# A change to a kernel

A Trainium2 kernel in raw Bass. Each change is traced through the code before it is run; then its result is given, and at the end why.

## The inputs

From the reference program:

~~~python
kernel_name = 'mk_flamingo_gated_d2_seqx_r8_74b1d4'
~~~

The reference program's inputs, by name, type and shape:

~~~text
x: float32 [4, 256, 256]
itok_BxS_13_99985: int32 [4, 256]
ctx_2048: float32 [4, 256, 256]
g_xattn: float32 [2]
g_ffn: float32 [2]
L0_ffn_w_gate: float32 [1024, 256]
L0_ffn_w_up: float32 [1024, 256]
L0_ffn_w_down: float32 [256, 1024]
L1_xattn_Wq: float32 [256, 2048]
L1_xattn_Wk: float32 [256, 2048]
L1_xattn_Wv: float32 [256, 2048]
L1_xattn_Wo: float32 [2048, 256]
L1_ffn_gate_w: float32 [32, 256]
L1_ffn_gate_bias: float32 [32]
L1_ffn_fc1_w: float32 [128, 256]
L1_ffn_fc2_w: float32 [256, 128]
L1_ffn_w1: float32 [32, 128, 128]
L1_ffn_w2: float32 [32, 128, 128]
L1_ffn_shared_up_w: float32 [512, 256]
L1_ffn_shared_down_w: float32 [256, 512]
~~~

## The kernel

This version passes the check below. Parts that the changes do not touch are left out, as marked.

~~~python
import concourse.bass as bass
from concourse import mybir
from contextlib import ExitStack
def flamingo_two_layer_kernel(nc, x, ids, ctx_t, g_xattn, g_ffn, w_gate_t, w_up_t, w_down_t,
                              w_qk, w_v, w_o, gate_w_t, gate_bias, fc1_t, fc2_t, w1_t, w2_t,
                              shared_up_t, shared_down_t, consts, cw_scratch, out, batches):
    F32, F32R, BF16, I32 = mybir.dt.float32, mybir.dt.float32r, mybir.dt.bfloat16, mybir.dt.int32
    ALU, ACT, AX = mybir.AluOpType, mybir.ActivationFunctionType, mybir.AxisListType
    P = 128
    T, D = x.shape
    NB = batches
    S = T // NB
    NT = T // P
    DC = D // P
    NG = 2
    GN = NT // NG
    GT = T // NG
    INTER = w_gate_t.shape[1]
    IC = INTER // P
    NH = w_qk.shape[0]
    E = gate_w_t.shape[1]
    NGRP, TOPG, TOPK = 4, 2, 8
    EG = E // NGRP
    SI = shared_up_t.shape[1]
    SC = SI // P
    LN_EPS, Q_EPS = 1e-5, 1e-5
    ROUTED_SCALE = 2.5
    TOK_PER_EXPERT = 12500 // NB
    ROUND = 12582912.0
    RSQRT_GUESS = float(0x5F3759DF - 2**31)
    QK_SCALE = float(P) ** -0.5
    W_COUNT = float(INTER * D)
    ctx = ExitStack()
    with ctx:
        def sb(name, shape, dt=F32, where=None):
            return (where or ctx).enter_context(nc.sbuf_tensor(name, shape, dt))
        def sem(name):
            return ctx.enter_context(nc.semaphore(name))
# ... lines 39 to 142 left out
        before = sb("before", [P, NGRP, NGRP], F32, region)
# ... lines 144 to 166 left out
        ps = ctx.enter_context(nc.psum_tensor("ps", [P, 8, 512], F32))
# ... lines 168 to 186 left out
        y0_filled, y0_taken = sem("y0_filled"), sem("y0_taken")
        wsum_done, wtot_filled, wscale_done, w_ternary = (
            sem("wsum_done"), sem("wtot_filled"), sem("wscale_done"), sem("w_ternary"))
        q1_ready, q1T_filled, q1T_done = sem("q1_ready"), sem("q1T_filled"), sem("q1T_done")
        had_copied = sem("had_copied")
        gate_filled, up0_filled, silu_done, inner_done = sem("gate_filled"), sem("up0_filled"), sem("silu_done"), sem("inner_done")
        fly_step, fly_done = sem("fly_step"), sem("fly_done")
        scales_ready = sem("scales_ready")
        fT_filled, fT_hi_done, fT_done = sem("fT_filled"), sem("fT_hi_done"), sem("fT_done")
        had_filled, s2_ready, q2_done, q2_clipped = sem("had_filled"), sem("s2_ready"), sem("q2_done"), sem("q2_clipped")
        q2T_filled, q2T_done, y1_filled, y1_taken = sem("q2T_filled"), sem("q2T_done"), sem("y1_filled"), sem("y1_taken")
        small_split = sem("small_split")
        qk_split, wv_split, wo_split = sem("qk_split"), sem("wv_split"), sem("wo_split")
        unit_filled, hi_done, lo_done = sem("unit_filled"), sem("hi_done"), sem("lo_done")
        max_done, exp_done, rsum_done, probs_done = sem("max_done"), sem("exp_done"), sem("rsum_done"), sem("probs_done")
        y2_filled, y2_taken = sem("y2_filled"), sem("y2_taken")
        su_hi_done, su_split = sem("su_hi_done"), sem("su_split")
        logit_filled, sc_done = sem("logit_filled"), sem("sc_done")
        xl_filled, xl_hi_done, xl_done = sem("xl_filled"), sem("xl_hi_done"), sem("xl_done")
        su_filled, su_relu, su_taken = sem("su_filled"), sem("su_relu"), sem("su_taken")
        y3_filled, y3_taken = sem("y3_filled"), sem("y3_taken")
        cw_ready, cwT_filled, cwT_done = sem("cw_ready"), sem("cwT_filled"), sem("cwT_done")
        w1_split = sem("w1_split")
        up_filled, relu_done, wa_done, e_z_done, down_done = (
            sem("up_filled"), sem("relu_done"), sem("wa_done"), sem("e_z_done"), sem("down_done"))
        yl_done, y4_filled, y4_taken = sem("yl_done"), sem("y4_filled"), sem("y4_taken")
        block = ctx.enter_context(nc.Block())
        STEP = ["S0", "S1", "Y0", "S2", "K0", "S3", "K1", "T0", "Y1", "T1", "V0", "T2",
                "Q0", "Q1", "T3", "O0", "V1", "O1"]
        RING = [u for u in STEP if u[0] != "Y"]
        BANK = {u: p % 4 for p, u in enumerate(RING)}
        RING0 = ["K0", "K1", "S0", "S1", "V0", "V1", "Z0", "T0", "T1", "S2", "S3", "Q0", "T2", "Q1", "T3", "O0", "O1"]
        BANK0 = {u: p % 4 for p, u in enumerate(RING0)}
        FIRST = ["K0", "K1", "V0", "V1", "V2", "V3", "Q0"]
        BEFORE_1 = len(FIRST) + len(RING0) - len(RING)
        LOOPED = NH // 4 * 4 - 4
        SPLITS = sum(u[0] != "S" for u in RING)
        def ring_of(i):
            if i == 0:
                return RING0
            if i == NH - 1:
                return [u for u in RING if u[0] not in "QKV"]
            return [u for u in RING if u[0] != "V"] if i == NH - 2 else RING
        def splits_of(i):
            return [u for u in ring_of(i) if u[0] != "S"]
        def filled(i, u, at=None):
            if at == NH - 1:
                return BEFORE_1 + len(RING) * (NH - 2) + len(ring_of(NH - 2)) + ring_of(at).index(u) + 1
            return i * len(RING) + ((BEFORE_1 if at != 0 else len(FIRST)) + ring_of(at).index(u) + 1)
        def split(i, u, at=None):
            if at == NH - 1:
                return BEFORE_1 + SPLITS * (NH - 2) + len(splits_of(NH - 2)) + splits_of(at).index(u) + 1
            return i * SPLITS + ((BEFORE_1 if at != 0 else len(FIRST)) + splits_of(at).index(u) + 1)
        def place(u, j):
            if u == "Z0":
                return "Q1", 0
            if u[0] == "V":
                return "V" + str(2 * (j % 2) + int(u[1])), 1 - j // 2
            return u, 1 - j % 2 if u[0] in "QK" else j % 2
        def split_before(i, u, at=None):
            if at == NH - 1:
                return split(NH - 2, u, NH - 2)
            if at == 1:
                return split(0, u, 0)
            return i * SPLITS + (split(0, u) - SPLITS)
        STAGES = [("G", 0), ("U", 0), ("C", 3), ("H", 2), ("F", 1), ("D", 3)]
        AFTER = {0: [("A", 0)], 1: [("A", 1)], 2: [("A", 2)], NT: [("N", 0)], NT + 1: [("A", 3), ("X", 0)],
                 NT + 2: [("X", 1), ("N", 1)]}
        STARTS = [["K0"], ["K1"], ["S0", "S1", "V0", "V1"]]
        REST = RING0[sum(len(us) for us in STARTS):]
        FFN = [("Q", 0)]
        for i in range(NT + 2):
            if i == GN - 1:
                FFN.append(("Q", 1))
            FFN += [(u, i - behind) for u, behind in STAGES if 0 <= i - behind < NT]
            FFN += AFTER.get(i, [])
        FFN += [("C", NT - 1), ("X", 1), ("D", NT - 1), ("X", 2), ("N", 1)]
        PAIRS = [4, 2, 6, 0]
        pair_of, user_before = {}, {}
        on_pair = [u for u in FFN if u[0] not in "DX"]
        for k, u in enumerate(on_pair):
            pair_of[u] = PAIRS[k % 4]
            user_before[u] = on_pair[k - 4] if k >= 4 else None
        XL_BANK = [3, 0]
        Y3_BANK = [0, 1, 3, 0]
        Y0_PAIR = [6, 0, 2, 6, 0, 2, 6, 0]
        pair_of["N", 1], user_before["N", 1] = pair_of["H", NT - 1], ("H", NT - 1)
        FIRST_OF = [(0, 1), (2, 3), (4, 5), (6,)]
        first_bank = {m: pair_of["A", n] + m % 2 for n, ms in enumerate(FIRST_OF) for m in ms}
        @block.sync
        def _(sp):
            sp.dma_start(xr[:, 0:GN, :], x[0:GT, :].rearrange("(n p) d -> p n d", p=P)).then_inc(ld_x[0], 16)
            sp.dma_start(cst[:, :, :], consts).then_inc(ld_const, 16)
            sp.dma_start(cT_raw[:, :, :], ctx_t.rearrange("(c p) n -> p c n", p=P)).then_inc(ld_ctx, 16)
            sp.dma_start(xr[:, GN:NT, :], x[GT:T, :].rearrange("(n p) d -> p n d", p=P)).then_inc(ld_x[1], 16)
            sp.dma_start(ids_row[:, :], ids.rearrange("(a t) -> a t", a=1).broadcast_to([P, T])).then_inc(ld_ids, 16)
            sp.dma_start(ids_col[:, :], ids.rearrange("(n p) -> p n", p=P),
                         allow_slow_non_contiguous=True).then_inc(ld_ids, 16)
            sp.dma_start(gl[:, 0:2], g_xattn.rearrange("(a t) -> a t", a=1).broadcast_to([P, 2])).then_inc(ld_gates, 16)
            sp.dma_start(gl[:, 2:4], g_ffn.rearrange("(a t) -> a t", a=1).broadcast_to([P, 2])).then_inc(ld_gates, 16)
            for i, (w, c) in enumerate(((w_gate_t, DC), (w_up_t, DC), (w_down_t, IC))):
                sp.dma_start(wraw[i][:, :].rearrange("p (c n) -> p c n", c=c),
                             w.rearrange("(c p) n -> p c n", p=P)).then_inc(ld_w[i], 16)
            for i in range(2):
                sp.dma_start(wqk_raw[i][:, :, :, :], w_qk[i]).then_inc(ld_qk[i], 16)
                sp.dma_start(wv_raw[i][:, :, :], w_v[i]).then_inc(ld_wv[i], 16)
                sp.dma_start(wo_raw[i][:, :], w_o[i]).then_inc(ld_wo[i], 16)
            sp.dma_start(fc1_raw[:, :, :], fc1_t.rearrange("(c p) n -> p c n", p=P)).then_inc(ld_small, 16)
            sp.dma_start(gw_raw[:, :, :], gate_w_t.rearrange("(c p) n -> p c n", p=P)).then_inc(ld_small, 16)
            sp.dma_start(fc2[:, :], fc2_t).then_inc(ld_small, 16)
            sp.dma_start(gbias[:, :], gate_bias.rearrange("(a t) -> a t", a=1).broadcast_to([P, E])).then_inc(ld_small, 16)
            def reload(i, j, pair):
                b = j % 2
                sp.wait_ge(qk_split, i + 1)
                sp.dma_start(wqk_raw[b][:, :, :, :], w_qk[i + 2]).then_inc(ld_qk[b], 16)
                if pair is not None:
                    sp.wait_ge(wv_split, pair + 1)
                    sp.dma_start(wv_raw[j // 2][:, :, :], w_v[pair + 2]).then_inc(ld_wv[j // 2], 16)
                sp.wait_ge(wo_split, i + 1)
                sp.dma_start(wo_raw[b][:, :], w_o[i + 2]).then_inc(ld_wo[b], 16)
            with sp.Fori(0, LOOPED // 4) as i:
                for j in range(4):
                    reload(i * 4 + j, j, None if j % 2 else i * 2 + j // 2)
            for j in range(2):
                reload(LOOPED + j, j, None)
            sp.wait_ge(y2_filled, 4)
            sp.dma_start(su_raw[:, :, :], shared_up_t.rearrange("(c p) n -> p c n", p=P)).then_inc(ld_shared, 16)
            sp.dma_start(sd[:, :, :], shared_down_t.rearrange("(c p) n -> p c n", p=P)).then_inc(ld_shared, 16)
            for i in range(2):
                sp.dma_start(w1_raw[i][:, :, :], w1_t[2 * i:2 * i + 2].rearrange("e p n -> p e n")).then_inc(ld_w1[i], 16)
                sp.dma_start(w2[i][:, :, :], w2_t[2 * i:2 * i + 2].rearrange("e p n -> p e n")).then_inc(ld_w2[i], 16)
            sp.wait_ge(cwT_done, 1)
            for n in range(NT):
                sp.dma_start(cw_scratch[:, n * P:(n + 1) * P],
                             cwT[(n % GN) * E:(n % GN + 1) * E, (n // GN) * P:(n // GN + 1) * P]).then_inc(cw_stored, 16)
            sp.wait_ge(cw_stored, 16 * NT)
            for j in range(4):
                sp.dma_start(cw_row[j][:, :], cw_scratch[j:j + 1, :].broadcast_to([P, T])).then_inc(ld_cw[j], 16)
            with sp.Fori(0, E // 4 - 1) as i:
                for b in range(2):
                    sp.wait_ge(w1_split, i * 2 + b + 1)
                    sp.dma_start(w1_raw[b][:, :, :], w1_t[bass.ds(i * 4 + (2 * b + 4), 2)].rearrange("e p n -> p e n")).then_inc(ld_w1[b], 16)
                    for j in (2 * b, 2 * b + 1):
                        sp.wait_ge(wa_done, i * 4 + j + 1)
                        sp.dma_start(cw_row[j][:, :], cw_scratch[bass.ds(i * 4 + (j + 4), 1), :].broadcast_to([P, T])).then_inc(ld_cw[j], 16)
                    sp.wait_ge(down_done, i * 4 + 2 * b + 2)
                    sp.dma_start(w2[b][:, :, :], w2_t[bass.ds(i * 4 + (2 * b + 4), 2)].rearrange("e p n -> p e n")).then_inc(ld_w2[b], 16)
            for g in range(NG):
                sp.wait_ge(y4_taken, GN * (g + 1))
                sp.dma_start(out[g * GT:(g + 1) * GT, :].rearrange("(n p) d -> p n d", p=P),
                             xr[:, g * GN:(g + 1) * GN, :]).then_inc(out_stored, 16)
            sp.wait_ge(out_stored, 16 * NG)
# ... lines 339 to 341 left out
            def own(ins):
                steps[0] += 1
                ins.then_inc(pool_step, 1)
                pool.wait_ge(pool_step, steps[0])
            nc.gpsimd.memset(ones[:, :], 1.0).then_inc(set_up, 1)
            nc.gpsimd.memset(zeros[:, :].bitcast(F32), 0.0).then_inc(set_up, 1)
            def high(dst, src):
                return nc.gpsimd.tensor_tensor(dst, src, zeros[:, 0:1].bitcast(F32).to_broadcast([P, src.shape[1]]), ALU.add)
# ... lines 350 to 353 left out
            def first_weights():
                for b in range(2):
                    pool.wait_ge(ld_qk[b], 16)
                    own(nc.gpsimd.tensor_copy(wqk_hi[b][:, :, :, :], wqk_raw[b][:, :, :, :]))
                    nc.gpsimd.tensor_tensor(wqk_lo[b][:, :, :, :], wqk_raw[b][:, :, :, :],
                                            wqk_hi[b][:, :, :, :].bitcast(F32), ALU.subtract).then_inc(qk_split, 1)
                pool.wait_ge(ld_wv[0], 16)
                own(nc.gpsimd.tensor_copy(wv_hi[:, :, :], wv_raw[0][:, :, :]))
                nc.gpsimd.tensor_tensor(wv_lo[:, :, :], wv_raw[0][:, :, :], wv_hi[:, :, :].bitcast(F32), ALU.subtract).then_inc(wv_split, 1)
# ... lines 363 to 387 left out
            def attend(i):
                for b in range(NB):
                    pool.wait_ge(rsum_done, i * NB + b + 1)
                    nc.gpsimd.tensor_tensor(probs[:, b, :, :], probs[:, b, :, :],
                                            rsum[:, b, :].unsqueeze(2).to_broadcast([P, 2, S]), ALU.mult).then_inc(probs_done, 1)
            def split_weights(par, load, qk, count):
                if qk:
                    pool.wait_ge(ld_qk[par], load + 32)
                    high(wqk_hi[par][:, :, :, :].rearrange("p w c n -> p (w c n)"), wqk_raw[par][:, :, :, :].rearrange("p w c n -> p (w c n)")).then_inc(pool_step, 1)
                pool.wait_ge(ld_wo[par], load + 16)
                high(wo_hi[par][:, :], wo_raw[par][:, :]).then_inc(pool_step, 1)
                pool.wait_ge(pool_step, count)
                if qk:
                    nc.gpsimd.tensor_tensor(wqk_lo[par][:, :, :, :], wqk_raw[par][:, :, :, :],
                                            wqk_hi[par][:, :, :, :].bitcast(F32), ALU.subtract).then_inc(qk_split, 1)
                nc.gpsimd.tensor_tensor(wo_lo[par][:, :], wo_raw[par][:, :], wo_hi[par][:, :].bitcast(F32),
                                        ALU.subtract).then_inc(wo_split, 1)
            def split_values(b, load, read, count):
                pool.wait_ge(ld_wv[b], load)
                pool.wait_ge(unit_filled, read)
                high(wv_hi[:, :, :].rearrange("p c n -> p (c n)"), wv_raw[b][:, :, :].rearrange("p c n -> p (c n)")).then_inc(pool_step, 1)
                pool.wait_ge(pool_step, count)
                nc.gpsimd.tensor_tensor(wv_lo[:, :, :], wv_raw[b][:, :, :], wv_hi[:, :, :].bitcast(F32), ALU.subtract).then_inc(wv_split, 1)
# ... lines 411 to 433 left out
            def split_w1(b, landed, count):
                pool.wait_ge(ld_w1[b], landed)
                high(w1_hi[b][:, :, :].rearrange("p e n -> p (e n)"), w1_raw[b][:, :, :].rearrange("p e n -> p (e n)")).then_inc(pool_step, 1)
                pool.wait_ge(pool_step, count)
                nc.gpsimd.tensor_tensor(w1_lo[b][:, :, :], w1_raw[b][:, :, :], w1_hi[b][:, :, :].bitcast(F32),
                                        ALU.subtract).then_inc(w1_split, 1)
# ... lines 440 to 447 left out
        def _(act):
            def norm_hi(k, g, bank):
                act.wait_ge(hT_filled, k * NG + g + 1)
                nc.scalar.activation(hT_hi[:, :, g * GT:(g + 1) * GT], ps[:, bank:bank + 2, :], ACT.Copy).then_inc(hT_hi_done, 1)
            act.wait_ge(ld_ctx, 16)
            nc.scalar.activation(cT_hi[:, :, :], cT_raw[:, :, :], ACT.Copy).then_inc(ctx_hi_done, 1)
            norm_hi(0, 0, 0)
            def sum_weight(i):
                act.wait_ge(ld_w[i], 16)
                return nc.scalar.activation(wq8[i][:, :], wraw[i][:, :], ACT.Abs, accum_out=wsum[:, i:i + 1])
            def first_expert(g):
                act.wait_ge(a_filled, NB * g + 1)
                nc.scalar.activation(a_sel[:, g, :, :], ps[:, 2:4, :], ACT.Copy).then_inc(a_first_copied, 1)
# ... lines 461 to 477 left out
            def tokens_back(g):
                act.wait_ge(q1T_filled, g + 1)
                b = pair_of["Q", g]
                nc.scalar.activation(qT[:, g, :, :], ps[:, b:b + 2, :], ACT.Copy, bias=-ROUND).then_inc(q1T_done, 1)
            def unit_dst(kind, half, par):
                if kind == "Q":
                    return qT_hi[par][:, half * GT:(half + 1) * GT], QK_SCALE
                if kind == "K":
                    return kT_hi[par][:, half * GT:(half + 1) * GT], 1.0
                if kind == "V":
                    return v_hi[par][:, 2 * half:2 * half + 2, :, :].rearrange("p n a d -> p (n a d)"), 1.0
                if kind == "T":
                    return pT_hi[:, half, :, :], 1.0
                return oT_hi[:, half * GT:(half + 1) * GT], 1.0
            def high_part(u, bank, par, at):
                act.wait_ge(unit_filled, at)
                dst, scale = unit_dst(u[0], int(u[1]), par)
                nc.scalar.activation(dst, ps[:, bank, :], ACT.Copy, scale=scale).then_inc(hi_done, 1)
            def attend(i, j, at=None, units=None):
                bank = BANK if at != 0 else BANK0
                for u in units or ring_of(at):
                    if u[0] == "S":
                        b = int(u[1])
                        act.wait_ge(max_done, i * NB + b + 1)
                        for t in range(2):
                            last = nc.scalar.activation(probs[:, b, t, :], ps[:, bank[u], t * S:(t + 1) * S], ACT.Exp,
                                                        bias=nmax[:, b, t:t + 1], accum_out=esum[:, b, t:t + 1])
                        last.then_inc(exp_done, 1)
                    else:
                        name, slot = place(u, j)
                        high_part(name, bank[u], slot, filled(i, u, at))
            tokens_back(0)
            for i in range(NT + 3):
                if i < NT:
                    act.wait_ge(gate_filled, i + 1)
                    b = pair_of["G", i]
                    nc.scalar.activation(inner[:, i % 2, :], ps[:, b:b + 2, :], ACT.Silu, scale=c_gate[:, i:i + 1])\
                        .then_inc(silu_done, 1)
                if i == GN - 1:
                    tokens_back(1)
                if 0 <= i - 3 < NT:
                    act.wait_ge(q2T_filled, i - 2)
                    b = pair_of["C", i - 3]
                    nc.scalar.activation(q2T[:, :, :], ps[:, b:b + 2, :], ACT.Copy, bias=-ROUND).then_inc(q2T_done, 1)
                if 0 <= i - 1 < NT:
                    act.wait_ge(fT_filled, i)
                    b = pair_of["F", i - 1]
                    nc.scalar.activation(fT_hi[:, :, :], ps[:, b:b + 2, :], ACT.Copy).then_inc(fT_hi_done, 1)
                if 0 <= i - 2 < NT:
                    act.wait_ge(s2_ready, i - 1)
                    b = pair_of["H", i - 2]
                    nc.scalar.activation(q2[:, :], ps[:, b:b + 2, :], ACT.Copy,
                                         scale=am2[:, i % 2, 2:3], bias=ROUND).then_inc(q2_done, 1)
                for u, n in AFTER.get(i, []):
                    if u == "N":
                        if n == 1:
                            attend(0, 0, 0, ["V0", "V1"])
                        norm_hi(1, n, pair_of["N", n])
                    elif u == "X":
                        attend(0, 0, 0, STARTS[n])
                    else:
                        for m in FIRST_OF[n]:
                            high_part(FIRST[m], first_bank[m], 0, m + 1)
            attend(0, 0, 0, ["S0", "S1"] + REST)
# ... lines 542 to 563 left out
            def expert(e, j, first):
                act.wait_ge(up_filled, e + (j + 1))
                if not (first and j < 2):
                    act.wait_ge(e_z_done, e + (j - 1))
                nc.scalar.activation(e_relu[j % 2][:, :], ps[:, 4 + 2 * (j % 2):6 + 2 * (j % 2), :], ACT.Relu).then_inc(relu_done, 1)
# ... lines 569 to 576 left out
        def _(dve):
            steps = [0]
            V = nc.vector
            def own(ins):
                steps[0] += 1
                ins.then_inc(dve_step, 1)
                dve.wait_ge(dve_step, steps[0])
            def stats(n):
                return V.bn_stats(st[:, n, :], xr[:, n, :])
            def factors(t0, t1):
                for n in range(t0, t1):
                    last = V.bn_aggr(mv[:, n, :], st[:, n, :])
                own(last)
                v, y, t = ln_v[:, t0:t1], ln_y[:, t0:t1], ln_t[:, t0:t1]
                own(V.tensor_scalar(v, mv[:, t0:t1, 1], LN_EPS, None, ALU.add))
                own(V.tensor_scalar(ln_i[:, t0:t1], v.bitcast(I32), 1, None, ALU.logical_shift_right))
                own(V.tensor_scalar(y.bitcast(I32), ln_i[:, t0:t1], -1.0, RSQRT_GUESS, ALU.mult, ALU.add))
                for _ in range(3):
                    own(V.scalar_tensor_tensor(t, y, 0.5, y, ALU.mult, ALU.mult))
                    own(V.tensor_tensor(t, t, v, ALU.mult))
                    own(V.scalar_tensor_tensor(y, t, 1.5, y, ALU.subtract, ALU.mult))
            def scaled(g):
                for n in range(g * GN, (g + 1) * GN):
                    last = V.tensor_scalar(h[:, n, :], xr[:, n, :], mv[:, n, 0:1], ln_y[:, n:n + 1], ALU.subtract, ALU.mult)
                return last
            def norm(g, counted=0):
                for n in range(g * GN + counted, (g + 1) * GN):
                    last = stats(n)
                own(last)
                factors(g * GN, (g + 1) * GN)
                return scaled(g)
            def norm_lo(k, g, bank):
                dve.wait_ge(hT_hi_done, k * NG + g + 1)
                s = slice(g * GT, (g + 1) * GT)
                V.tensor_tensor(hT_lo[:, :, s], ps[:, bank:bank + 2, :], hT_hi[:, :, s].bitcast(F32), ALU.subtract).then_inc(hT_done, 1)
            dve.wait_ge(ld_x[0], 16)
            norm(0).then_inc(h_ready, 1)
# ... lines 614 to 626 left out
            def gates_and_means():
                dve.wait_ge(tanh_done, 1)
                own(V.tensor_scalar(tgm[:, :, :], tgm[:, :, :], tg[:, 0:1], None, ALU.mult))
                dve.wait_ge(wtot_filled, 1)
                own(V.tensor_scalar(wmean[:, :], ps[:, 7, 0:3], 1.0 / W_COUNT, Q_EPS, ALU.mult, ALU.max))
                V.tensor_scalar(fdown[:, :], wmean[:, 2:3], tg[:, 2:3], 1.0 / 128.0, ALU.mult, ALU.mult)
                V.reciprocal(wscale[:, :], wmean[:, :]).then_inc(wscale_done, 1)
# ... lines 634 to 653 left out
            def add_experts(tiles, counted=None):
                before = {}
                for e in range(NB):
                    for n in tiles:
# ... lines 658 to 667 left out
                        else:
                            ins.then_inc(y0_taken, 1)
                    if e == 0 and counted is not None:
                        dve.wait_ge(y0_taken, counted + 1)
                        stats(counted)
            def quantise(g):
# ... lines 674 to 687 left out
                V.tensor_scalar(c_gate[:, s], am_c[:, s], wmean[:, 0:1], None, ALU.mult).then_inc(scales_ready, 1)
            def low_part(u, bank, par, at):
                dve.wait_ge(hi_done, at)
                kind, half = u[0], int(u[1])
                s, n = slice(half * GT, (half + 1) * GT), slice(2 * half, 2 * half + 2)
                src = ps[:, bank, :]
                if kind == "Q":
                    ins = V.scalar_tensor_tensor(qT_lo[par][:, s], src, QK_SCALE, qT_hi[par][:, s].bitcast(F32),
                                                 ALU.mult, ALU.subtract)
                elif kind == "K":
                    ins = V.tensor_tensor(kT_lo[par][:, s], src, kT_hi[par][:, s].bitcast(F32), ALU.subtract)
                elif kind == "V":
                    ins = V.tensor_tensor(v_lo[par][:, n, :, :].rearrange("p n a d -> p (n a d)"), src,
                                          v_hi[par][:, n, :, :].rearrange("p n a d -> p (n a d)").bitcast(F32), ALU.subtract)
                elif kind == "T":
                    ins = V.tensor_tensor(pT_lo[:, half, :, :].rearrange("p c q -> p (c q)"), src,
                                          pT_hi[:, half, :, :].rearrange("p c q -> p (c q)").bitcast(F32), ALU.subtract)
                else:
                    ins = V.tensor_tensor(oT_lo[:, s], src, oT_hi[:, s].bitcast(F32), ALU.subtract)
                ins.then_inc(lo_done, 1)
            def take_max(i, u, bank, at=None):
                dve.wait_ge(unit_filled, filled(i, u, at))
                V.tensor_reduce(nmax[:, int(u[1]), :], ps[:, bank, :].rearrange("p (t k) -> p t k", t=2), AX.X, ALU.max,
                                negate=True).then_inc(max_done, 1)
            def invert_sum(i, b):
                dve.wait_ge(exp_done, i * NB + b + 1)
                V.reciprocal(rsum[:, b, :], esum[:, b, :]).then_inc(rsum_done, 1)
            def attend(i, j, at=None):
                units = ring_of(at)
                for u in [v for v in units if v[0] == "S"] + [v for v in units if v[0] != "S"]:
                    if u[0] == "S":
                        take_max(i, u, BANK[u], at)
                    else:
                        name, slot = place(u, j)
                        low_part(name, BANK[u], slot, split(i, u, at))
                    for b in {"S1": [0], "S2": [1, 2], "K0": [3], "T0": [] if "K0" in units else [3]}.get(u, []):
                        invert_sum(i, b)
            def attend_first(units):
                for u in units:
                    if u[0] == "r":
                        invert_sum(0, int(u[1]))
                    elif u[0] == "S":
                        take_max(0, u, BANK0[u], 0)
                    else:
                        name, slot = place(u, 0)
                        low_part(name, BANK0[u], slot, split(0, u, 0))
# ... lines 734 to 742 left out
            for i in range(NT + 3):
# ... lines 744 to 748 left out
                if i < NT:
                    b = pair_of["U", i]
                    dve.wait_ge(silu_done, i + 1)
                    dve.wait_ge(up0_filled, i + 1)
# ... lines 753 to 758 left out
                if 0 <= i - 2 < NT:
                    n = i - 2
                    b, a = pair_of["H", n], am2[:, n % 2, :]
                    dve.wait_ge(had_filled, n + 1)
                    own(V.tensor_reduce(a[:, 0:1], ps[:, b:b + 2, :], AX.XY, ALU.max, apply_absolute_value=True))
# ... lines 764 to 767 left out
                if 0 <= i - 3 < NT:
                    n = i - 3
                    dve.wait_ge(y1_filled, n + 1)
                    dve.wait_ge(dve_step, steps[0])
                    V.scalar_tensor_tensor(xr[:, n, :], ps[:, pair_of["C", n], 0:D], am2[:, n % 2, 3:4], xr[:, n, :],
                                           ALU.mult, ALU.add).then_inc(y1_taken, 1)
                if 0 <= i - 1 < NT:
                    n = i - 1
                    b = pair_of["F", n]
                    dve.wait_ge(fT_hi_done, n + 1)
                    V.tensor_tensor(fT_lo[:, :, :].rearrange("p c t -> p (c t)"), ps[:, b:b + 2, :].rearrange("p a n -> p (a n)"),
                                    fT_hi[:, :, :].rearrange("p c t -> p (c t)").bitcast(F32), ALU.subtract).then_inc(fT_done, 1)
                if 0 <= i - 2 < NT:
                    dve.wait_ge(q2_done, i - 1)
                    V.tensor_scalar(q2[:, :], q2[:, :], ROUND + 127.0, ROUND - 128.0, ALU.min, ALU.max).then_inc(q2_clipped, 1)
                if 0 <= i - 3 < NT:
                    dve.wait_ge(y1_taken, i - 2)
                    last = stats(i - 3)
                if i == NT + 2:
                    own(last)
                    factors(GN, NT)
                    scaled(1).then_inc(h_ready, 1)
                for u, n in AFTER.get(i, []):
                    if u == "N":
                        if n == 1:
                            attend_first(["S0", "V0", "V1"])
                        norm_lo(1, n, pair_of["N", n])
                    elif u == "X":
                        if n == 0:
                            attend_first(["K0"])
                    else:
                        for m in FIRST_OF[n]:
                            low_part(FIRST[m], first_bank[m], 0, m + 1)
            attend_first(["S1", "r0", "r1", "Z0", "T0", "T1", "S2", "S3", "r2", "Q0", "r3"] + REST[REST.index("T2"):])
# ... lines 802 to 866 left out
            def expert(e, j, landed, first):
                up = ps[:, 4 + 2 * (j % 2):6 + 2 * (j % 2), :].rearrange("p b t -> p (b t)")
                dve.wait_ge(relu_done, e + (j + 1))
                dve.wait_ge(ld_cw[j], landed)
                V.scalar_tensor_tensor(e_wa[j % 2][:, :], up, 0.0, cw_row[j][:, :], ALU.max, ALU.mult).then_inc(wa_done, 1)
                dve.wait_ge(wa_done, e + (j + 1))
                if not (first and j < 2):
                    dve.wait_ge(down_done, e + (j - 1))
                V.tensor_tensor(e_z[j % 2][:, :], e_wa[j % 2][:, :], e_relu[j % 2][:, :], ALU.mult).then_inc(e_z_done, 1)
            for j in range(4):
                expert(0, j, 16, True)
            with dve.Fori(1, E // 4) as i:
                for j in range(4):
                    expert(i * 4, j, i * 16 + 16, False)
            dve.wait_ge(y3_taken, NT)
            for n in range(NT):
                dve.wait_ge(y4_filled, n // 2 + 1)
                V.scalar_tensor_tensor(xr[:, n, :], ps[:, 4 + n // 2, (n % 2) * D:(n % 2 + 1) * D], tg[:, 3:4], xr[:, n, :],
                                       ALU.mult, ALU.add).then_inc(y4_taken, 1)
        @block.tensor
        def _(pe):
            mm = nc.tensor.matmul
            def product(dst, lhs, rhs, first=True, last=True, check=True):
                (l_hi, l_lo), (r_hi, r_lo) = lhs, rhs
                kw = {} if check else {"skip_group_check": True}
                mm(dst, l_lo, r_hi, start=first, stop=False, **kw)
                mm(dst, l_hi, r_lo, start=False, stop=False, **kw)
                return mm(dst, l_hi, r_hi, start=False, stop=last, **kw)
            def both(hi, lo, *at):
                return hi[at], lo[at]
            A = slice(None)
            def transpose_norm(k, g, bank):
                pe.wait_ge(h_ready, k * NG + g + 1)
                for c in range(DC):
                    for j in range(GN):
                        last = nc.tensor.transpose(ps[:, bank + c, j * P:(j + 1) * P], h[:, g * GN + j, c * P:(c + 1) * P], ident)
                last.then_inc(hT_filled, 1)
            def unit(u, bank, par, j=0):
                kind, half = u[0], int(u[1])
                dst = ps[:, bank, :]
                s = slice(half * GT, (half + 1) * GT)
                if kind in "QK":
                    w = "QK".index(kind)
                    src = (hT_hi, hT_lo) if kind == "Q" else (cT_hi, cT_lo)
                    for c in range(DC):
                        last = product(dst, both(wqk_hi[par], wqk_lo[par], A, w, c, A), both(*src, A, c, s), c == 0, c == DC - 1)
                elif kind == "V":
                    for n in range(2):
                        t = half * 2 + n
                        for c in range(DC):
                            last = product(dst[:, n * 2 * P:(n + 1) * 2 * P], both(cT_hi, cT_lo, A, c, slice(t * P, (t + 1) * P)),
                                           both(wv_hi, wv_lo, A, c, A), c == 0, c == DC - 1)
                elif kind == "S":
                    for t in range(2):
                        q0 = half * S + t * P
                        last = product(dst[:, t * S:(t + 1) * S], both(qT_hi[par], qT_lo[par], A, slice(q0, q0 + P)),
                                       both(kT_hi[par], kT_lo[par], A, slice(half * S, (half + 1) * S)))
                elif kind == "T":
                    for k in range(2):
                        for t in range(2):
                            last = nc.tensor.transpose(dst[:, k * S + t * P:k * S + (t + 1) * P],
                                                       probs[:, half, t, k * P:(k + 1) * P], ident)
                else:
                    pair = j // 2
                    for b in (2 * half, 2 * half + 1):
                        for k in range(2):
                            last = product(dst[:, (b % 2) * S:(b % 2 + 1) * S], both(v_hi[pair], v_lo[pair], A, 2 * b + k, par, A),
                                           both(pT_hi, pT_lo, A, b, k, A), k == 0, k == 1)
                last.then_inc(unit_filled, 1)
            w_gate = wq8[0][:, :].rearrange("p (c n) -> p c n", c=DC)
            w_up = wq8[1][:, :].rearrange("p (c n) -> p c n", c=DC)
            w_down = wq8[2][:, :].rearrange("p (c n) -> p c n", c=IC)
            freed = {"Q": q1T_done, "G": silu_done, "U": inner_done, "C": y1_taken, "H": q2_done, "F": fT_done,
                     "A": lo_done, "N": hT_done}
            def fill(u, n):
                if u != "D":
                    b, user = pair_of[u, n], user_before[u, n]
                    if user:
                        done = user[1] + 1
                        if user[0] == "A":
                            done = FIRST_OF[user[1]][-1] + 1
                        elif user[0] == "N":
                            done += NG
                        pe.wait_ge(freed[user[0]], done)
                    else:
                        pe.wait_ge(a_taken, (NB - 1) * NG)
                        if b in Y0_PAIR:
                            pe.wait_ge(y0_taken, NT - Y0_PAIR[::-1].index(b))
                if u == "Q":
                    pe.wait_ge(q1_ready, n + 1)
                    for c in range(DC):
                        for j in range(GN):
                            last = nc.tensor.transpose(ps[:, b + c, j * P:(j + 1) * P], qtok[:, j, c * P:(c + 1) * P], ident)
                    last.then_inc(q1T_filled, 1)
                elif u in "GU":
                    pe.wait_ge(q1T_done, n // GN + 1)
                    pe.wait_ge(scales_ready, n // GN + 1)
                    pe.wait_ge(w_ternary, 1 if u == "G" else 2)
                    w = w_gate if u == "G" else w_up
                    for half in range(2):
                        for d in range(DC):
                            last = mm(ps[:, b + half, :], qT[:, n // GN, d, n % GN * P:(n % GN + 1) * P],
                                      w[:, d, half * 512:(half + 1) * 512], start=(d == 0), stop=(d == DC - 1))
                    last.then_inc(gate_filled if u == "G" else up0_filled, 1)
                elif u == "F":
                    pe.wait_ge(fly_done, n + 1)
                    for c in range(IC):
                        last = nc.tensor.transpose(ps[:, b + c // 4, (c % 4) * P:(c % 4 + 1) * P], inner[:, n % 2, c * P:(c + 1) * P], ident)
                    last.then_inc(fT_filled, 1)
                elif u == "H":
                    pe.wait_ge(fT_done, n + 1)
                    pe.wait_ge(had_copied, 1)
                    for k in range(IC // 2):
                        dst = ps[:, b + k // 2, (k % 2) * 2 * P:(k % 2 + 1) * 2 * P]
                        for m, part in enumerate((fT_lo, fT_hi)):
                            for a in range(2):
                                last = mm(dst, part[:, 2 * k + a, :], had[:, a, :], start=(m + a == 0), stop=(m + a == 2))
                    last.then_inc(had_filled, 1)
                elif u == "N":
                    transpose_norm(1, n, b)
                elif u == "A":
                    pe.wait_ge(qk_split, 1)
                    pe.wait_ge(wv_split, 1)
                    if n >= 3:
                        pe.wait_ge(hT_done, NG + n - 2)
                    for m in FIRST_OF[n]:
                        unit(FIRST[m], first_bank[m], 0)
                elif u == "C":
                    pe.wait_ge(q2_clipped, n + 1)
                    for c in range(IC):
                        last = nc.tensor.transpose(ps[:, b + c // 4, (c % 4) * P:(c % 4 + 1) * P], q2[:, c * P:(c + 1) * P], ident)
                    last.then_inc(q2T_filled, 1)
                else:
                    pe.wait_ge(q2T_done, n + 1)
                    pe.wait_ge(w_ternary, 3)
                    for c in range(IC):
                        last = mm(ps[:, pair_of["C", n], 0:D], q2T[:, c, :], w_down[:, c, :], start=(c == 0), stop=(c == IC - 1))
                    last.then_inc(y1_filled, 1)
            pe.wait_ge(ld_const, 16)
            transpose_norm(0, 0, 0)
            pe.wait_ge(ctx_done, 1)
            for g in range(NG):
                pe.wait_ge(hT_done, g + 1)
                for e in range(NB):
                    if e >= 2 or g:
                        before_e = (e - 2) % NB
                        before_g = g if e >= 2 else g - 1
                        if before_e == 0:
                            pe.wait_ge(a_first_copied, before_g + 1)
                        else:
                            pe.wait_ge(a_taken, (NB - 1) * before_g + before_e)
                    for f in range(DC):
                        for c in range(DC):
                            last = product(ps[:, 2 + 2 * (e % 2) + f, :],
                                           both(cT_hi, cT_lo, A, c, slice(e * S + f * P, e * S + (f + 1) * P)),
                                           both(hT_hi, hT_lo, A, c, slice(g * GT, (g + 1) * GT)), c == 0, c == DC - 1)
                    last.then_inc(a_filled, 1)
                    if g == 0 and e == 1:
                        transpose_norm(0, 1, 0)
                    if g == 0 and e == 2:
                        pe.wait_ge(set_up, 2)
                        pe.wait_ge(wsum_done, 1)
                        mm(ps[:, 7, 0:3], ones[:, :], wsum[:, :], start=True, stop=True).then_inc(wtot_filled, 1)
            for g in range(NG):
                pe.wait_ge(z_done, g + 1)
                for n in range(g * GN, (g + 1) * GN):
                    if n == NT - 1:
                        fill("Q", 0)
                    if n == 0:
                        pe.wait_ge(wscale_done, 1)
                    elif n == 2:
                        pe.wait_ge(a_taken, (NB - 1) * NG)
                    elif n >= 3:
                        pe.wait_ge(y0_taken, n - 2)
                    for b in range(2):
                        for c in range(DC):
                            last = product(ps[:, Y0_PAIR[n] + b, :],
                                           both(z_hi, z_lo, A, g, c, slice((n - g * GN) * P, (n - g * GN + 1) * P)),
                                           both(cT_hi, cT_lo, A, c, slice(b * 2 * S, (b + 1) * 2 * S)), c == 0, c == DC - 1)
                    last.then_inc(y0_filled, 1)
            def add_head(half, par, o_split, w_split, final=False):
                pe.wait_ge(wo_split, w_split)
                pe.wait_ge(lo_done, o_split)
                for n in range(half * GN, (half + 1) * GN):
                    last = product(ps[:, 4 + n // 2, (n % 2) * D:(n % 2 + 1) * D],
                                   both(oT_hi, oT_lo, A, slice(n * P, (n + 1) * P)), (wo_hi[par][:, :], wo_lo[par][:, :]),
                                   False, final and n % 2 == 1, check=False)
                    if final and n % 2:
                        last.then_inc(y2_filled, 1)
            def attend(i, j, pair, at=None, order=None):
                units = ring_of(at)
                before_step = ring_of(at - 1 if at else None)
                bank = BANK0 if at == 0 else BANK
                bank_before = BANK0 if at == 1 else BANK
                for u in order or STEP:
                    if u[0] == "Y":
                        add_head(int(u[1]), 1 - j % 2, split_before(i, "O" + u[1], at), i)
                        continue
                    if u not in units:
                        continue
                    earlier = [v for v in units[:units.index(u)] if bank[v] == bank[u]]
                    if not earlier and at == 0:
                        pe.wait_ge(y1_taken, NT - 1)
                        pe.wait_ge(fT_done, NT)
                    elif not earlier:
                        pe.wait_ge(lo_done, split_before(i, [v for v in before_step if bank_before[v] == bank[u]][-1], at))
                    elif earlier[-1][0] == "S":
                        pe.wait_ge(exp_done, i * NB + int(earlier[-1][1]) + 1)
                    else:
                        pe.wait_ge(lo_done, split(i, earlier[-1], at))
                    if u in ("S0", "S2"):
                        if at == 0:
                            pe.wait_ge(lo_done, len(FIRST) if u == "S0" else split(0, "Z0", 0))
                        else:
                            pe.wait_ge(lo_done, split_before(i, "Q" + str(int(u[1]) // 2), at))
                    if u == "Z0":
                        pe.wait_ge(hT_done, 2 * NG)
                    if u == "K0":
                        pe.wait_ge(qk_split, i + 2)
                    if u == "V0":
                        pe.wait_ge(wv_split, pair + 2)
                    if u[0] == "T":
                        pe.wait_ge(probs_done, i * NB + int(u[1]) + 1)
                    if u[0] == "O":
                        pe.wait_ge(lo_done, split(i, "T" + str(2 * int(u[1]) + 1), at))
                    name, slot = place(u, j)
                    unit(name, bank[u], slot, j)
            for u, n in FFN[1:]:
                if u == "X":
                    attend(0, 0, 0, 0, STARTS[n])
                else:
                    fill(u, n)
            attend(0, 0, 0, 0, REST)
            pe.wait_ge(y1_taken, NT)
            pe.wait_ge(hT_done, 2 * NG)
            for b in range(4):
                mm(ps[:, 4 + b, :], zeros[:, 0:P], zeros[:, :], start=True, stop=False, skip_group_check=True)
            for j in range(1, 4):
                attend(j, j, j // 2, j)
            with pe.Fori(1, LOOPED // 4) as i:
                for j in range(4):
                    attend(i * 4 + j, j, i * 2 + j // 2)
            for j in range(4):
                attend(LOOPED + j, j, (LOOPED + j) // 2, LOOPED + j)
            for half in range(2):
                add_head(half, 1, split(NH - 1, "O" + str(half), NH - 1), NH, final=True)
            pe.wait_ge(lo_done, split(NH - 1, "O1", NH - 1))
            pe.wait_ge(small_split, 1)
            transpose_norm(2, 0, 0)
            pe.wait_ge(y2_taken, NT)
            transpose_norm(2, 1, 4)
            for g in range(NG):
                pe.wait_ge(hT_done, 2 * NG + g + 1)
                for n in range(g * GN, (g + 1) * GN):
                    for c in range(DC):
                        last = product(ps[:, 2, n * E:(n + 1) * E], both(hT_hi, hT_lo, A, c, slice(n * P, (n + 1) * P)),
                                       both(gw_hi, gw_lo, A, c, A), c == 0, c == DC - 1)
                last.then_inc(logit_filled, 1)
            for g in range(NG):
                for c in range(DC):
                    last = product(ps[:, XL_BANK[g], :], both(fc1_hi, fc1_lo, A, c, A),
                                   both(hT_hi, hT_lo, A, c, slice(g * GT, (g + 1) * GT)), c == 0, c == DC - 1)
                last.then_inc(xl_filled, 1)
            pe.wait_ge(su_split, 1)
            for n in range(NG * SC):
                g, m = n // SC, n % SC
                if g:
                    pe.wait_ge(su_taken, n - SC + 1)
                for c in range(DC):
# ... lines 1136 to 1156 left out
            def up(e, j, split_count, free):
                pe.wait_ge(w1_split, split_count)
                if free:
                    pe.wait_ge(wa_done, e + (j - 1))
                    pe.wait_ge(relu_done, e + (j - 1))
                w = both(w1_hi[j // 2 % 2], w1_lo[j // 2 % 2], A, j % 2, A)
                for t in range(2):
                    last = product(ps[:, 4 + 2 * (j % 2) + t, :], w, both(xl_hi, xl_lo, A, slice(t * 512, (t + 1) * 512)))
                last.then_inc(up_filled, 1)
            def experts(e, i, final):
                for j in range(4):
                    if not (final and j >= 2):
                        up(e, j + 2, i * 2 + ((j + 2) // 2 + 1), True)
                    pe.wait_ge(e_z_done, e + (j + 1))
                    pe.wait_ge(ld_w2[j // 2], i * 16 + 16)
                    for t in range(2):
                        last = mm(ps[:, t, :], w2[j // 2][:, j % 2, :], e_z[j % 2][:, t * 512:(t + 1) * 512],
                                  start=False, stop=final and j == 3, skip_group_check=True)
                    last.then_inc(down_done, 1)
# ... lines 1176 to 1188 left out
def kernel(**inputs):
# ... lines 1190 to 1193 left out
    B, S, D = a["x"].shape
    T, P = B * S, 128
    heads = a["L1_xattn_Wq"].shape[1] // P
    def head_columns(w):
        return w.reshape(D // P, P, heads, P).transpose(2, 1, 0, 3)
# ... lines 1199 to 1226 left out
    args = [nc.dram_tensor(k, v.shape, mybir.dt.from_np(v.dtype), kind="ExternalInput").ap() for k, v in arrays.items()]
    experts = a["L1_ffn_gate_w"].shape[0]
    scratch = nc.dram_tensor("cw_scratch", (experts, T), mybir.dt.float32, kind="Internal").ap()
    out = nc.dram_tensor("out", (T, D), mybir.dt.float32, kind="ExternalOutput").ap()
# ... lines 1231 to 1234 left out
~~~

## The check

Each version is built for the chip and then run in the instruction-level simulator with its race detector on. The run must end, and the outputs must be finite and agree with the reference within bounds. A version can fail by a data race, a semaphore race, a deadlock, NaN or inf, wrong values, a read of memory that it has not written, or a refusal by the build. The simulator fills memory that was never written with NaN and refuses most reads of bytes that still belong to an earlier tile.

## Change 1, to the kernel above

~~~diff
--- before.py
+++ after.py
@@ -249,7 +249,7 @@
             if at == 1:
                 return split(0, u, 0)
             return i * SPLITS + (split(0, u) - SPLITS)
-        STAGES = [("G", 0), ("U", 0), ("C", 3), ("H", 2), ("F", 1), ("D", 3)]
+        STAGES = [("H", 2), ("G", 0), ("U", 0), ("C", 3), ("F", 1), ("D", 3)]
         AFTER = {0: [("A", 0)], 1: [("A", 1)], 2: [("A", 2)], NT: [("N", 0)], NT + 1: [("A", 3), ("X", 0)],
                  NT + 2: [("X", 1), ("N", 1)]}
         STARTS = [["K0"], ["K1"], ["S0", "S1", "V0", "V1"]]
~~~

### Trace

1. One hunk. `STAGES` moves `("H", 2)` from fourth place to first; its lag stays 2. `FFN` is built from it, so the PE issue order changes, and through `on_pair` also `pair_of`, `user_before` and `first_bank`: PSUM pairs 4, 2, 6, 0 and the `freed` waits of PE. No SBUF buffer changes. The bodies of the ACT and DVE loops keep their own order.

2. Sizes: `Y0_PAIR` is indexed by n and has eight entries, and PE's S unit uses two 128-row tiles per batch, so NT = 8, GN = 4, NB = 4. New `on_pair`, with k and pair: Q0 k0/4, G0 k1/2, U0 k2/6, A0 k3/0, G1 k4/4, U1 k5/2, F0 k6/6, A1 k7/0, H0 k8/4, G2 k9/2, U2 k10/6, F1 k11/0, A2 k12/4, Q1 k13/2, H1 k14/6, G3 k15/0, U3 k16/4, C0 k17/2, F2 k18/6.

3. Do the first users still respect what stood in the banks before? Q0, G0, U0 and A0 keep k0 to k3 and their pairs, so the `a_taken` and `y0_taken` waits in the `else` branch see the same values. Closed by `user_before[u] = on_pair[k - 4] if k >= 4 else None`.

4. Are H's operands ready when it goes first in an iteration? H0 is issued at i = 2 and waits `pe.wait_ge(fT_done, n + 1)`, that is 1. F0 was issued at i = 1, and DVE's `.then_inc(fT_done, 1)` for it is in its i = 1 trip. H0 takes pair 4 after G1 with `silu_done` >= 2, from ACT's i = 1 trip. Operand and bank are both covered.

5. Trip i = 2, the rest. G2 waits `inner_done` 2, U2 waits `fT_done` 1, F1 waits `lo_done` 4 for A1 (`FIRST_OF[1][-1] + 1`), all from trip 1. A2 takes pair 4 after H0 and waits `q2_done` 1. ACT in trip 2 does silu 2, then fT_hi for F1, then q2 for H0; F1 is issued on PE before A2, so ACT reaches q2. DVE's reduce of H0 precedes `s2_ready`, presumably raised in its unprinted lines 764 to 767, and ACT waits on that before q2. Trip 2 completes.

6. Trip i = 3 on PE: Q1 waits `silu_done` 3. H1 waits U2's `inner_done` 3 and `fT_done` 2. G3 waits `fT_done` 2. U3 waits `lo_done` 6 from A2. C0 waits `q1T_done` 2 and `q2_clipped` 1. Each is raised in trip 2, or by ACT's `tokens_back(1)`, which comes after silu 3 in trip 3. The lines of `quantise` that raise `q1_ready` are partly left out; whatever they do, F2 comes behind Q1 on this queue.

7. F2, k18: the fourth user before it is k14, H1. So `pe.wait_ge(freed[user[0]], done)` becomes `q2_done` >= 2. Who raises `q2_done` to 2? Only ACT's `.then_inc(q2_done, 1)` for n = i - 2 = 1, in trip i = 3. In that same trip the block `if 0 <= i - 1 < NT` comes earlier and executes `act.wait_ge(fT_filled, i)`, which is `fT_filled` >= 3. The third increment of `fT_filled` is `last.then_inc(fT_filled, 1)` of F2, after F2's wait. PE waits for ACT and ACT waits for PE.

8. Can a queue pass its wait? The Trainium skill's PSUM page says ScalarE's queue is strict FIFO, and its TensorE page limits TensorE's reordering to pulling LDWEIGHTS ahead, with matmuls in program order. Neither q2 for H1 nor F2's transposes can go around. No other line increments `q2_done` or `fT_filled`. DVE does not help: its trip 3 does reach H1's `had_filled` 2, but the q2 activation stays behind ACT's blocked wait.

9. Comparison with the old order: there k − 4 from F(i−1) was G(i) in a full trip, freed by `silu_done`, which ACT raises at the top of the trip. The old order therefore had no such cycle. In later full trips the new order again gives H(i−2) before F(i−1), for example F3 behind H2, so the cycle is not an accident of Q1 or A2.

10. Could a data race be met first? Up to k17, every reused pair waits on the `freed` semaphore of its last reader: q1T for Q, silu for G, inner for U, fT low part for F, lo for A, q2 for H. No unordered bank access appears before F2.

11. Forecast: the certain cycle at F2 (PE on `q2_done` 2, ACT on `fT_filled` 3) holds on every schedule and comes before any output is stored. A hang is expected; no competing fault was found ahead of it.

Verdict before the run: it deadlocks (chance of passing: 2 in 100).

### Result

The version deadlocked.

~~~text
DeadlockException: Deadlock detected!
simulate(): machine quiescent with 17 timeline(s) still parked — deadlock:
  core 0 I-1786: parked on SemWait { wait: SyncWait { sync_type: semaphore, id: 171, ant_name: Some("y1_filled"), wait_mode: sem_ge_imm, wait_value: Some(1), wait_reg: None }, receive_overhead_ns: 11 }
  core 0 I-335: parked on SemWait { wait: SyncWait { sync_type: semaphore, id: 158, ant_name: Some("inner_done"), wait_mode: sem_ge_imm, wait_value: Some(5), wait_reg: None }, receive_overhead_ns: 8 }
  core 0 I-3383: parked on SemWait { wait: SyncWait { sync_type: semaphore, id: 167, ant_name: Some("q2_done"), wait_mode: sem_ge_imm, wait_value: Some(2), wait_reg: None }, receive_overhead_ns: 12 }
  core 0 I-6255: parked on SemWait { wait: SyncWait { sync_type: semaphore, id: 176, ant_name: Some("wo_split"), wait_mode: sem_ge_reg, wait_value: None, wait_reg: Some("SP_tmp_80") }, receive_overhead_ns: 0 }
  core 0 I-694: parked on SemWait { wait: SyncWait { sync_type: semaphore, id: 162, ant_name: Some("fT_filled"), wait_mode: sem_ge_imm, wait_value: Some(3), wait_reg: None }, receive_overhead_ns: 8 }
[cut]
~~~

## Trying a fix

Step 7 found it: `q2_done` 2 parks PE at F2, `fT_filled` 3 parks ACT, and `y1_filled` 1 holds DVE behind D0. ACT must copy H before F. The reorder also puts H7 in pair 0, unguarded against K0 and shared with N1; C6's pair 4 suits N1.

~~~diff
--- before.py
+++ after.py
@@ -271,5 +271,5 @@
         Y3_BANK = [0, 1, 3, 0]
         Y0_PAIR = [6, 0, 2, 6, 0, 2, 6, 0]
-        pair_of["N", 1], user_before["N", 1] = pair_of["H", NT - 1], ("H", NT - 1)
+        pair_of["N", 1], user_before["N", 1] = pair_of["C", NT - 2], ("C", NT - 2)
         FIRST_OF = [(0, 1), (2, 3), (4, 5), (6,)]
         first_bank = {m: pair_of["A", n] + m % 2 for n, ms in enumerate(FIRST_OF) for m in ms}
@@ -520,8 +520,4 @@
                     b = pair_of["C", i - 3]
                     nc.scalar.activation(q2T[:, :, :], ps[:, b:b + 2, :], ACT.Copy, bias=-ROUND).then_inc(q2T_done, 1)
-                if 0 <= i - 1 < NT:
-                    act.wait_ge(fT_filled, i)
-                    b = pair_of["F", i - 1]
-                    nc.scalar.activation(fT_hi[:, :, :], ps[:, b:b + 2, :], ACT.Copy).then_inc(fT_hi_done, 1)
                 if 0 <= i - 2 < NT:
                     act.wait_ge(s2_ready, i - 1)
@@ -529,4 +525,8 @@
                     nc.scalar.activation(q2[:, :], ps[:, b:b + 2, :], ACT.Copy,
                                          scale=am2[:, i % 2, 2:3], bias=ROUND).then_inc(q2_done, 1)
+                if 0 <= i - 1 < NT:
+                    act.wait_ge(fT_filled, i)
+                    b = pair_of["F", i - 1]
+                    nc.scalar.activation(fT_hi[:, :, :], ps[:, b:b + 2, :], ACT.Copy).then_inc(fT_hi_done, 1)
                 for u, n in AFTER.get(i, []):
                     if u == "N":
@@ -1068,4 +1068,5 @@
                     if not earlier and at == 0:
                         pe.wait_ge(y1_taken, NT - 1)
+                        pe.wait_ge(q2_done, NT)
                         pe.wait_ge(fT_done, NT)
                     elif not earlier:
~~~

ACT now raises `q2_done` for H(i-2) before it waits for F(i-1); it needs `s2_ready`, which DVE likely raises before its `y1_filled` wait. The single `q2` stays guarded by the earlier `q2T_filled` wait. At the tail K0 waits until H7 is copied, which depends on nothing behind K0, and N1 returns to pair 4 after `y1_taken` 7. The remaining risk is an order fixed in left-out lines, such as 764 to 767. Chance of passing: 88 in 100.

The patched version passed the check.

The run confirms the four hunks together: the version ends with correct values and no reported race; it was not run on a chip. The cycle is cured with H still first in `STAGES`. No run tested the two tail hunks alone. ACT's F copy now waits behind `s2_ready`, whose place in left-out DVE lines was guessed, and K0 behind H7's copy. For banks 0 to 3, `pe.wait_ge(y1_taken, NT - 1)` now looks surplus.

## Why change 1 failed

The deciding rule comes from the code: two in-order streams must not each be parked on a wait for an instruction that stands behind the other's wait. Before the change, F in a full trip reused G's pair, freed at the top of ACT's trip. At the tail C6 held pair 0, so K0's `y1_taken` wait covered bank 0, and H7 held pair 4. With both queues in order as step 8 says, a chip would hang too (not run).

The trace in hindsight. The forecast was right, and step 7 decided it. Step 1 is wrong in one detail: `first_bank` does not change, since every A unit follows the stages of its trip and keeps its index in `on_pair` (A0 k3, A1 k7, A2 k12, A3 k45 in both orders). The trace stops its recount at F2, so it does not reach the tail, where H7 and C6 exchange pairs 0 and 4; the patched version had to follow that exchange. The result agrees with step 8's remark that DVE gets through H1's `had_filled` 2, since the parked `y1_filled` wait comes later in that trip. Step 5 presumed `s2_ready` from unprinted DVE lines, and step 6 left `q1_ready` open; the park at F2 fits both having been met. Step 10's claim is consistent with a run that ended in this deadlock.

To carry over. When reordering stages whose buffers rotate by issue position, recompute, through to the tail, which earlier user each stage now waits on, and check that the engine that frees that user does so before it waits for the stage itself or for anything issued behind it on the same queue.
